# A change to a kernel

A Trainium2 kernel in raw Bass. Each change is traced through the code before it is run; then its result is given, and at the end why.

## The inputs

From the reference program:

~~~python
kernel_name = 'mk_conv_preact_d4_conv_nchw64_r2_ab813c'
~~~

The reference program's inputs, by name, type and shape:

~~~text
x: float32 [16, 32, 32, 32]
L0_conv_codebooks: float32 [8, 512, 32]
L1_conv_w_hidden: float32 [192, 32]
L1_conv_b_hidden: float32 [192]
L1_conv_w_dw: float32 [192, 3, 3]
L1_conv_b_dw: float32 [192]
L1_conv_w_proj: float32 [32, 64]
L1_conv_b_proj: float32 [32]
L1_conv_ln_w: float32 [64]
L1_conv_ln_b: float32 [64]
L2_conv_w_ud: float32 [32, 32, 9]
L2_conv_b_ud: float32 [32]
L2_conv_w_du: float32 [32, 32, 9]
L2_conv_b_du: float32 [32]
L2_conv_w_lr: float32 [32, 32, 9]
L2_conv_b_lr: float32 [32]
L2_conv_w_rl: float32 [32, 32, 9]
L2_conv_b_rl: float32 [32]
L3_conv_w_off: float32 [18, 32, 3, 3]
L3_conv_b_off: float32 [18]
L3_conv_g_gn_off: float32 [18]
L3_conv_b_gn_off: float32 [18]
L3_conv_w_dsc: float32 [32, 32, 9, 1]
L3_conv_b_dsc: float32 [32]
L3_conv_g_gn: float32 [32]
L3_conv_b_gn: float32 [32]
~~~

## The kernel

This version passes the check below. Parts that the changes do not touch are left out, as marked.

~~~python
from contextlib import ExitStack
import concourse.bass as bass
from concourse import mybir
F32 = mybir.dt.float32
BF16 = mybir.dt.bfloat16
F16 = mybir.dt.float16
U32 = mybir.dt.uint32
ALU = mybir.AluOpType
ACT = mybir.ActivationFunctionType
AX_X = mybir.AxisListType.X
P = 128
B, C, H, W = 16, 32, 32, 32
G = P // C
J = B // G
HW = H * W
BANK = 512
EPS = 1e-5
START = 1
NC, K = 8, 512
HALF = HW // 2
# ... lines 21 to 31 left out
WIDE = max(GROUPS)
MISC = 2 * WIDE
SPREAD, PICK = MISC, MISC + 1
FIRST_CONSTS = ("part_mask", "eps")
FAR = ("pool", "act", "act", "act")
KEPT = 4
# ... lines 38 to 40 left out
def prime(nc, semaphores):
    with nc.Block() as block:
        @block.sync
        def _(sp):
            for s in semaphores:
                sp.sem_inc(s, START)
def block_l0(nc, ps, X, io, const, w1):
    ident16, iota, eps = const["ident16"], const["iota"], const["eps"]
    minus_iota, one, block_ones = const["minus_iota"], const["one"], const["block_ones"]
    with ExitStack() as ctx:
        def t(name, shape, dt=F32):
            return ctx.enter_context(nc.sbuf_tensor("l0_" + name, shape, dt))
        semaphores = []
        def sem(name):
            semaphores.append(ctx.enter_context(nc.semaphore("l0_" + name)))
            return semaphores[-1]
# ... lines 57 to 59 left out
        std = t("std", [P, J])
        rstd = t("rstd", [P, J])
# ... lines 62 to 82 left out
        step = t("step", [P, KEPT, HALF])
# ... lines 84 to 101 left out
        s_gn = [sem("gn_first"), sem("gn_rest")]
        s_std = sem("std")
# ... lines 104 to 116 left out
        s_step = sem("step")
        s_middle = sem("middle_picked")
        s_off = sem("off_middle")
# ... lines 120 to 124 left out
        s_out = sem("out")
# ... lines 126 to 447 left out
            def normalise(j):
                for h in range(2):
                    at = j * HW + h * HALF
                    nc.vector.tensor_scalar(res[:, 2 * j + h, :], X[:, at:at + HALF], mv[:, j, 0:1],
                                            rstd[:, j:j + 1], ALU.subtract, ALU.mult).then_inc(s_res, 1)
# ... lines 453 to 470 left out
            nc.vector.scalar_tensor_tensor(out=csq_left[:], in0=csq[:], scalar=const["part_mask"][:, 0:1],
                                           in1=ps[:, 0, :], op0=ALU.mult, op1=ALU.add).then_inc(s_csq, 1)
# ... lines 473 to 477 left out
            nc.vector.scalar_tensor_tensor(out=csq_left[:], in0=csq[:], scalar=const["part_mask"][:, 1:2],
                                           in1=csq_left[:], op0=ALU.mult, op1=ALU.add).then_inc(s_csq, 1)
# ... lines 480 to 559 left out
PATCH = 8
PAIRS = H // PATCH
TOKT = HW // P
HID = 6 * C
QC = 2 * C
PADW = W + 2
TAPROWS = 3 * C + 4
PIX = PATCH * PATCH
PRODS = 4 + 4 * (PIX - 4) // 2
L1_WEIGHTS = ("l1_wh", "l1_wd", "l1_fa", "l1_fb", "l1_fc", "l1_lnw", "l1_lnb", "l1_wp", "l1_bp")
def block_l1(nc, ps, X, io, const, w1):
    ident, eps = const["ident"], const["eps"]
    with ExitStack() as ctx:
        def t(name, shape, dt=F32):
            return ctx.enter_context(nc.sbuf_tensor("l1_" + name, shape, dt))
        semaphores = []
        def sem(name):
            semaphores.append(ctx.enter_context(nc.semaphore("l1_" + name)))
            return semaphores[-1]
        stats = t("stats", [P, J, 2, 6])
        mv = t("mv", [P, J, 2])
        std = t("std", [P, J])
        rstd = t("rstd", [P, J])
        xpad = t("xpad", [P, J, H + 2, PADW])
        xt = t("xt", [P, 3, 3, HW])
        xi = t("xi", [TAPROWS, 3, G, HW])
# ... lines 586 to 603 left out
        s_gn = [sem("gn_first"), sem("gn_rest")]
        s_std = sem("std")
# ... lines 606 to 608 left out
        s_xi = [sem(f"xi{g}") for g in range(G)]
        s_conv = sem("conv")
# ... lines 611 to 623 left out
        s_out = sem("out")
# ... lines 625 to 628 left out
        def lay_tap(copy, n, j):
            kx, ky = divmod(n, 3)
            image = xpad[:, bass.ds(j, 1), ky:ky + H, kx:kx + W].rearrange("p j y x -> p (j y) x")
            src = image.rearrange("p (a r) (b c) -> p a b r c", r=PATCH, c=PATCH)
# ... lines 633 to 656 left out
        def _(pe):
            pe.wait_ge(s_wc, START + 1)
            pe.wait_ge(s_in, START + 16 * G)
            def conv(g, j, pairs):
                if pairs[0] == 0:
                    pe.wait_ge(s_xi[g], START + j * (16 * 3) + 16 * 3)
                for py in pairs:
# ... lines 664 to 667 left out
                    for u in range(2):
                        for ky in range(3):
                            at = P * (2 * py + u)
                            mm = pe.matmul(ps[:, py % 2, HID * u:HID * (u + 1)],
# ... lines 672 to 674 left out
            def dft(g, j, first):
# ... lines 676 to 680 left out
                for m, at in ((fa, 0), (fb, QC)):
                    for h in range(2):
                        rows = slice(PIX * h, PIX * (h + 1))
                        pe.matmul(ps[0:PRODS, 2 + 2 * h + (at > 0), :], m[rows, :],
                                  qkv[rows, g, :, at:at + QC], start=True, stop=True).then_inc(s_dft, 1)
            def inverse(g, j):
                pe.wait_ge(s_prod, START + j * (2 * G) + (2 * g + 2))
                for h in range(2):
                    mm = pe.matmul(ps[PIX * h:PIX * (h + 1), 4, :], fc[:], prod[:, h, :],
                                   start=True, stop=True)
                mm.then_inc(s_inv, 1)
            def turn(g, j, next_dft=True):
# ... lines 693 to 695 left out
                for py in range(PAIRS):
                    mm = pe.transpose(ps[:, 5, P * py:P * (py + 1)],
                                      y[3][:, 2 * py:2 * py + 2, :].rearrange("p t c -> p (t c)"), ident[:])
                mm.then_inc(s_tr, 1)
            def project(g, j):
# ... lines 701 to 705 left out
                for u in range(2):
                    rows = slice(QC * u, QC * (u + 1))
                    mm = pe.matmul(ps[C * g:C * g + C, 6 + u, :], wp[rows, :], yt[rows, :],
                                   start=True, stop=True)
                mm.then_inc(s_proj, 1)
            def quarter(j, prev, last):
                for g in range(G):
                    ahead = (g + 1, j) if g + 1 < G else None if last else (0, j + 1)
# ... lines 714 to 732 left out
        def _(act):
            for i, js in enumerate((range(1), range(1, J))):
                act.wait_ge(s_gn[i], START + 3 * len(js))
                nc.scalar.activation(std[:, js.start:js.stop], mv[:, js.start:js.stop, 1], ACT.Sqrt,
                                     bias=eps[:]).then_inc(s_std, 1)
# ... lines 738 to 753 left out
            def add_bias(j):
                act.wait_ge(s_proj, START + j * G + G)
                act.wait_ge(s_out, START + j * PAIRS)
                for u in range(2):
                    nc.scalar.activation(biased[:, u, :], ps[:, 6 + u, :], ACT.Identity,
                                         bias=bp[:]).then_inc(s_biased, 1)
            def quarter(j, prev, last):
                for g in range(G):
                    ahead = (g + 1, j) if g + 1 < G else None if last else (0, j + 1)
# ... lines 763 to 774 left out
                    nc.scalar.activation(pstd[:], vsum[:], ACT.Sqrt, bias=eps[:],
                                         scale=1.0 / QC).then_inc(s_pstd, 1)
# ... lines 777 to 812 left out
        def _(dve):
            for i, js in enumerate((range(1), range(1, J))):
                for j in js:
                    for h in range(2):
                        at = j * HW + h * HALF
# ... lines 818 to 837 left out
            def add_output(j):
                xj = X[:, bass.ds(j * HW, HW)].rearrange("p (a r b c) -> p b a r c", r=PATCH, b=PAIRS, c=PATCH)
                for u in range(2):
                    dve.wait_ge(s_biased, START + j * 2 + (u + 1))
                    src = biased[:, u, :].rearrange("p (a x r c) -> p x a r c", x=2, r=PATCH, c=PATCH)
                    for x in range(2):
                        nc.vector.tensor_tensor(xj[:, 2 * u + x], xj[:, 2 * u + x], src[:, x],
                                                ALU.add).then_inc(s_out, 1)
            def quarter(j, prev, last):
                for g in range(G):
                    for h in range(2):
                        dve.wait_ge(s_dft, START + j * (4 * G) + (4 * g + h + 3))
                        dve.wait_ge(s_qf, START + j * (2 * G) + (2 * g + h + 1))
                        nc.vector.tensor_tensor(prod[:, h, :], qf[:, h, :], ps[0:PRODS, 3 + 2 * h, :],
                                                ALU.mult).then_inc(s_prod, 1)
# ... lines 853 to 855 left out
                    nc.vector.tensor_reduce(msum[:], patches, AX_X, ALU.add).then_inc(s_ln, 1)
                    dve.wait_ge(s_ln, START + j * (G * LN_STEPS) + (base + 1))
                    nc.vector.tensor_scalar(mean[:], msum[:], 1.0 / QC, None, ALU.mult).then_inc(s_ln, 1)
                    dve.wait_ge(s_ln, START + j * (G * LN_STEPS) + (base + 2))
                    nc.vector.tensor_tensor(cen[:], patches, mean[:, :, None].to_broadcast([P, TOKT, QC]),
                                            ALU.subtract).then_inc(s_ln, 1)
                    dve.wait_ge(s_pool, START + j * (3 * G) + (3 * G) + (3 * g + 1))
                    nc.vector.tensor_reduce(vsum[:], sq[:], AX_X, ALU.add).then_inc(s_ln, 1)
                    if not last and g < 2:
                        for i in range(G):
                            dve.wait_ge(s_xi[i], START + j * (16 * 3) + 16 * 3)
# ... lines 867 to 869 left out
                    nc.vector.reciprocal(prstd[:], pstd[:]).then_inc(s_ln, 1)
                    dve.wait_ge(s_ln, START + j * (G * LN_STEPS) + (base + 5))
                    nc.vector.tensor_tensor(y[0][:], cen[:], prstd[:, :, None].to_broadcast([P, TOKT, QC]),
                                            ALU.mult).then_inc(s_ln, 1)
                    dve.wait_ge(s_pool, START + j * (3 * G) + (3 * G) + (3 * g + 2))
                    nc.vector.tensor_tensor(y[2][:], y[1][:], lnb[:, None, :].to_broadcast([P, TOKT, QC]),
                                            ALU.add).then_inc(s_ln, 1)
                    if g == 0 and prev is not None:
                        add_output(prev)
            quarter(0, None, False)
            with dve.Fori(0, J - 2) as prev:
                quarter(prev + 1, prev, False)
            quarter(J - 1, J - 2, True)
            add_output(J - 1)
            dve.wait_ge(s_out, START + PAIRS * J)
TAPS = 9
MARGIN = TAPS // 2
BLK = W // G
ROW = BLK + 2
# ... lines 889 to 903 stand in the diff
        rstd = t("rstd", [P, J])
        xn = t("xn", [P, J, HW])
        rows = t("rows", [P, H, B, ROW])
        columns = t("columns", [P, W, B, ROW])
        wt = t("wt", [P, DIRS, len(SHIFTS), P])
        bias = t("bias", [P, DIRS])
        s_in = sem("in")
        s_border = sem("border")
        s_gn = [sem("gn_first"), sem("gn_rest")]
        s_std = sem("std")
        s_xn = sem("xn")
        s_later = sem("later_weights")
        s_zero = sem("zero")
        s_turned = sem("turned")
        s_left = {e: sem("left_" + e) for e in ("act", "dve")}
# ... lines 919 to 936 stand in the diff
                b = J * n + 2 * half
                return z.rearrange("p (j y x) -> p j y x", j=2, y=H), \
                    rows[:, :, b:b + 2, 1:1 + BLK].rearrange("p y j x -> p j y x")
            first = 4 * BLK // 2 * half + n
            return z.rearrange("p (x b y) -> p x b y", x=BLK // 2, b=B), \
                columns[:, first:first + 4 * (BLK // 2 - 1) + 1:4, :, 1:1 + BLK]
        def leave(copy, e, turn, half, wait):
            wait(s_turned, START + 2 * turn + half + 1)
# ... lines 945 to 951 stand in the diff
            sp.dma_start(wt[:], io["l2_w"]).then_inc(s_in, 16)
            sp.dma_start(bias[:], io["l2_b"]).then_inc(s_in, 16)
            for name in L3_WEIGHTS:
# ... lines 955 to 960 stand in the diff
                for edge in (0, ROW - 1):
                    nc.gpsimd.memset(seq[:, :, :, edge:edge + 1], 0.0).then_inc(s_border, 1)
            pool.wait_ge(s_turned, START + 2)
            nc.gpsimd.memset(xz[:], 0.0).then_inc(s_zero, 1)
            pool.wait_ge(s_zero, START + 1)
        @block.tensor
        def _(pe):
            def part(n):
                return slice(C * n, C * n + C)
            def move(dst, n, q, moving):
                return pe.matmul(ps[part(q), dst, :], ident[part(n), part(n)], moving, start=True, stop=True)
            for half in range(2):
                pe.wait_ge(s_xn, START + 2 * half + 2)
                for q in range(G):
                    for g in range(G):
                        image = xn[part(g), 2 * half:2 * half + 2].rearrange("p j (y x q) -> p q j y x", q=G, x=BLK)
                        mm = move(2 * g + half, g, q, image[:, q])
                mm.then_inc(s_turned, 1)
            for e in s_left:
# ... lines 980 to 996 stand in the diff
                    for q in range(G):
                        at = 1 + BLK // 2 * half
                        mm = move(2 * q + half, q, r, rows[part(q), r::4, :, at:at + BLK // 2].rearrange("p y b x -> p x b y"))
                mm.then_inc(s_turned, 1)
# ... lines 1001 to 1007 stand in the diff
                    for r in range(G):
                        b = J * g + 2 * half
                        mm = move(2 * r + half, r, g, columns[part(r), :, b:b + 2, 1:1 + BLK].rearrange("p x j y -> p j y x"))
                mm.then_inc(s_turned, 1)
        @block.scalar
        def _(act):
            for half in range(2):
                act.wait_ge(s_gn[half], START + 6)
                nc.scalar.activation(std[:, 2 * half:2 * half + 2], mv[:, 2 * half:2 * half + 2, 1], ACT.Sqrt,
                                     bias=eps[:]).then_inc(s_std, 1)
            act.wait_ge(s_border, START + 4)
# ... lines 1019 to 1024 stand in the diff
            for half in range(2):
                js = range(2 * half, 2 * half + 2)
                for j in js:
                    for h in range(2):
                        at = j * HW + h * HALF
                        nc.vector.bn_stats(stats[:, j, h, :], X[:, at:at + HALF]).then_inc(s_gn[half], 1)
                dve.wait_ge(s_gn[half], START + 4)
                for j in js:
                    nc.vector.bn_aggr(mv[:, j, :], stats[:, j]).then_inc(s_gn[half], 1)
                dve.wait_ge(s_std, START + half + 1)
                nc.vector.reciprocal(rstd[:, js.start:js.stop], std[:, js.start:js.stop]).then_inc(s_gn[half], 1)
                dve.wait_ge(s_gn[half], START + 7)
                for j in js:
                    nc.vector.tensor_scalar(xn[:, j, :], X[:, j * HW:(j + 1) * HW], mv[:, j, 0:1], rstd[:, j:j + 1],
                                            ALU.subtract, ALU.mult).then_inc(s_xn, 1)
            dve.wait_ge(s_border, START + 4)
            for half in range(2):
                leave(nc.vector.tensor_copy, "dve", 0, half, dve.wait_ge)
            def step(d, i, parity, n):
                dve.wait_ge(s_z, START + n + 1)
                z = ps[:, parity, 0:P].rearrange("p (b x) -> p b x", b=B)
                row = line(d, current(d, i))
                nc.vector.scalar_tensor_tensor(out=row, in0=z, scalar=bias[:, d:d + 1], in1=row,
                                               op0=ALU.add, op1=ALU.max).then_inc(s_line, 1)
# ... lines 1049 to 1067 stand in the diff
EPITCH = W + 2 * MID
OFFC = SNAKE + 1
POINTS = [k for d in range(1, MID + 1) for k in (MID - d, MID + d)]
ITEMS = [(3, 0), (5, 0), (2, 0), (6, 0), (2, 1), (1, 0), (6, 1), (7, 0), (1, 1), (1, 2), (0, 0), (7, 1), (7, 2), (8, 0),
         (0, 1), (0, 2), (0, 3), (8, 1), (8, 2), (8, 3)]
# ... lines 1073 to 1075 left out
ROWS = H // 2
TERMS, SUMS, RAMPS, CUMS = 6, 6, 3, 2
SIDE, CUM, RAMP, ACC = 0, 1, 3, 6
PARTIALS = 2 * C
FIRST_OF = [next(n for n, it in enumerate(ITEMS) if it[0] == k) for k in POINTS]
LAST_OF = [max(n for n, it in enumerate(ITEMS) if it[0] == k) for k in POINTS]
RAMP_OF = {}
for _n, (_k, _m) in enumerate(ITEMS):
    for _e in range(2):
        if _m:
            RAMP_OF[2 * _n + _e] = len(RAMP_OF)
# ... lines 1087 to 1107 stand in the diff
        w_off, avg, cols, sums, part_mask, minus, w_dsc, stack = (w3[name] for name in L3_WEIGHTS)
        raw = t("raw", [P, 2, HW])
        stats = t("stats", [P, 2, 2, 6])
        mv = t("mv", [P, 2, 2])
        gstat = t("gstat", [P, 2, 8])
        off = t("off", [P, HW])
        left = t("left", [P, HW])
        rounded = t("rounded", [P, HW], BF16)
# ... lines 1116 to 1129 stand in the diff
        s_bend = sem("bend")
        s_conv = sem("conv")
        s_raw = [sem("raw_off"), sem("raw_out")]
        s_gs = [sem("gs_off"), sem("gs_out")]
# ... lines 1134 to 1139 stand in the diff
        s_cum = sem("cum")
        s_ramp = sem("ramp")
        s_term = sem("term")
        s_sum = sem("sum")
        s_used = sem("used")
        s_partial = sem("partial")
        s_joined = sem("joined")
        s_y = sem("y")
        s_out = sem("out")
        s_store = sem("store")
# ... lines 1150 to 1170 stand in the diff
                    sp.dma_start(out[J * g + j].rearrange("c h w -> c (h w)"),
                                 X[C * g:C * g + C, HW * j:HW * (j + 1)]).then_inc(s_store, 16)
            sp.wait_ge(s_store, START + 16 * G * J)
        @block.tensor
        def _(pe):
            def group_average(norm, j, a):
                pe.wait_ge(s_gs[norm], START + j * GS + (3 if a == 0 else 6))
# ... lines 1178 to 1191 stand in the diff
            def running_sum(p, c):
                j, h = divmod(p, 2)
                n = p * NP + c
# ... lines 1195 to 1201 stand in the diff
                    if LAST_OF[point] > FIRST_OF[point]:
                        pe.wait_ge(s_ramp, START + before * NR + RAMP_OF[2 * LAST_OF[point] + 1] + 1)
                pe.matmul(ps[:, CUM + n % CUMS, :], ones[:, c, :], parts[:, j % 2, HALF * h:HALF * (h + 1)],
                          start=True, stop=True).then_inc(s_cum, 1)
            def accumulate(operands, first, last):
                for q, (k, values) in enumerate(operands):
                    for r in range(2):
                        rows = slice(PARTIALS * r, PARTIALS * (r + 1))
                        mm = pe.matmul(grid(ps[PARTIALS * q:PARTIALS * (q + 1), ACC + r, :]), w_dsc[rows, k, rows],
                                       values(rows), start=first, stop=last, skip_group_check=True)
                return mm
            def terms(p, i):
# ... lines 1214 to 1216 left out
                operands = [(ITEMS[n][0], lambda rows, b=(p * NI + n) % SUMS: grid(isum[rows, b, :]))
                            for n in (2 * i, 2 * i + 1)]
                accumulate(operands, i == 0, i == NI // 2 - 1).then_inc(s_used, 1)
            def own_rows(p, o):
                j, h = divmod(p, 2)
                at = MID + ROWS * h
                accumulate([(k, lambda rows, k=k: xe[rows, j, at:at + ROWS, k:k + W]) for k in OWN[o]], False, False)
            def join(p):
                pe.wait_ge(s_partial, START + 2 * p + 2)
                for r in range(2):
# ... lines 1227 to 1236 stand in the diff
            for c in range(CUMS):
                running_sum(0, c)
            pe.wait_ge(s_edge, START + 4)
            for p in range(PASSES):
                j, h = divmod(p, 2)
                for i in range(NI // 2):
# ... lines 1243 to 1254 left out
                    if h == 0:
                        if i == 1 and j:
                            pe.wait_ge(s_raw[1], START + 2 * j - 1)
# ... lines 1258 to 1263 left out
                        if i == 3 and j + 1 < J:
                            if j:
                                pe.wait_ge(s_raw[1], START + 2 * j)
                            else:
                                pe.wait_ge(s_gstd[0], START + 1)
                        if i in (3, 4, 5) and j + 1 < J:
                            offset_conv(j + 1, 0, range(i - 3, i - 2))
                        if i == 7 and j + 1 < J:
                            pe.wait_ge(s_raw[0], START + 2 * j + 3)
                        if i in (7, 8) and j + 1 < J:
                            offset_conv(j + 1, 1, range(i - 7, i - 6))
# ... lines 1275 to 1291 left out
                    if i == NI // 2 - 1 and p + 1 < PASSES:
                        for c in range(CUMS, 2 * CUMS):
                            running_sum(p + 1, c)
                            if h == 0 and j + 1 < J and c == CUMS:
                                offset_conv(j + 1, 1, range(2, 3))
            pe.wait_ge(s_raw[1], START + PASSES - 1)
            join(PASSES - 1)
            for a in range(2):
# ... lines 1300 to 1320 stand in the diff
                nc.scalar.activation(gstat[:, norm, 2:3], ps[:, SIDE, 1:2], ACT.Sqrt,
# ... lines 1322 to 1338 stand in the diff
            def output(j):
                act.wait_ge(s_gs[1], START + j * GS + GS)
                if j:
                    act.wait_ge(s_out, START + j)
                nc.scalar.activation(y[:], raw[:, 1, :], ACT.Relu, bias=gstat[:, 1, 5:6],
                                     scale=gstat[:, 1, 4:5]).then_inc(s_y, 1)
            def copy_partial(p):
                act.wait_ge(s_used, START + (p + 1) * (NI // 2))
                if p:
                    act.wait_ge(s_joined, START + p)
                for r in range(2):
                    nc.scalar.copy(partial[:, r, :], ps[:, ACC + r, :]).then_inc(s_partial, 1)
# ... lines 1351 to 1359 stand in the diff
                    if m:
                        c = POINTS.index(k)
                        act.wait_ge(s_cum, START + p * NP + (c + 1))
                        act.wait_ge(s_term, START + p * NT + 2 * FIRST_OF[c] + 2)
                        for e, sign in enumerate((1.0, -1.0)):
# ... lines 1365 to 1368 left out
                            nc.scalar.activation(ps[:, RAMP + q % RAMPS, :], ps[:, CUM + (p * NP + c) % CUMS, :],
                                                 ACT.Relu, bias=minus[:, m:m + 1], scale=sign).then_inc(s_ramp, 1)
# ... lines 1371 to 1379 left out
                    if h == 1 and j + 1 < J:
# ... lines 1381 to 1384 left out
                        if n == 12:
                            offsets(j + 1)
                        if n == 15:
                            middle_part(j + 1)
# ... lines 1389 to 1401 left out
        def _(pool):
            a, b = MID, MID + W
            def extend(j):
# ... lines 1405 to 1409 left out
                pool.wait_ge(s_xe, START + j + 1)
                for i, (dst, src) in enumerate(edges):
                    if i == 2:
                        pool.wait_ge(s_edge, START + j * 4 + 2)
                    nc.gpsimd.tensor_copy(dst, src).then_inc(s_edge, 1)
            def slope(j):
                pool.wait_ge(s_edge, START + j * 4 + 4)
                nc.gpsimd.tensor_tensor(down[:, j % 2], xe[:, j, 1:, :], xe[:, j, :-1, :],
                                        ALU.subtract).then_inc(s_down, 1)
            def bow(j):
                pool.wait_ge(s_down, START + j + 1)
                nc.gpsimd.tensor_tensor(bend[:, j % 2], down[:, j % 2, 1:, :], down[:, j % 2, :-1, :],
                                        ALU.subtract).then_inc(s_bend, 1)
# ... lines 1423 to 1427 left out
            for p in range(PASSES):
                j, h = divmod(p, 2)
                for n in range(NI):
# ... lines 1431 to 1435 left out
                    nc.gpsimd.tensor_tensor(isum[:, it % SUMS, :], term[:, t0, :], term[:, t0 + 1, :],
                                            ALU.add).then_inc(s_sum, 1)
                    if j + 1 < J and n == 3:
                        slope(j + 1) if h == 0 else bow(j + 1)
                    if h == 1 and j and n == 19:
                        pool.wait_ge(s_y, START + j)
                        xj = X[:, (j - 1) * HW:j * HW]
# ... lines 1443 to 1463 stand in the diff
                if h == 1:
                    dve.wait_ge(s_gs[norm], START + j * GS + 2)
                    nc.vector.bn_aggr(mv[:, norm, :], stats[:, norm]).then_inc(s_gs[norm], 1)
            def spread_of(norm, j):
                g = gstat[:, norm, :]
                dve.wait_ge(s_gavg[norm], START + j * 2 + 1)
                nc.vector.tensor_scalar(g[:, 7:8], ps[:, SIDE, 0:1], -1.0, None, ALU.mult).then_inc(s_gs[norm], 1)
                dve.wait_ge(s_gs[norm], START + j * GS + 4)
                nc.vector.tensor_scalar(g[:, 0:1], mv[:, norm, 0:1], g[:, 7:8], None, ALU.add).then_inc(s_gs[norm], 1)
                dve.wait_ge(s_gs[norm], START + j * GS + 5)
                nc.vector.tensor_scalar(g[:, 1:2], g[:, 0:1], g[:, 0:1], mv[:, norm, 1:2],
                                        ALU.mult, ALU.add).then_inc(s_gs[norm], 1)
            def gain_of(norm, j):
                g = gstat[:, norm, :]
                dve.wait_ge(s_gstd[norm], START + j + 1)
                nc.vector.reciprocal(g[:, 3:4], g[:, 2:3]).then_inc(s_gs[norm], 1)
                dve.wait_ge(s_gs[norm], START + j * GS + 7)
                nc.vector.tensor_scalar(g[:, 4:5], g[:, 3:4], cols[:, 3 * norm + 1:3 * norm + 2], None,
                                        ALU.mult).then_inc(s_gs[norm], 1)
                dve.wait_ge(s_gs[norm], START + j * GS + 8)
# ... lines 1484 to 1502 stand in the diff
                    c = POINTS.index(k)
                    if n == 0 and h == 0:
                        dve.wait_ge(s_down, START + j + 1)
                    if n == ITEMS.index((2, 1)) and h == 0:
                        dve.wait_ge(s_bend, START + j + 1)
                    for e in range(2):
# ... lines 1509 to 1515 left out
                        dst = grid(term[:, q % TERMS, :])
                        if m == 0:
                            at = MID - e + ROWS * h
                            nc.vector.scalar_tensor_tensor(
                                out=dst, in0=grid(ps[:, CUM + (p * NP + c) % CUMS, :]), scalar=0.0,
                                in1=down[:, j % 2, at:at + ROWS, k:k + W], op0=ALU.min if e else ALU.max,
                                op1=ALU.mult).then_inc(s_term, 1)
                        else:
                            at = MID + (-m if e else m) - 1 + ROWS * h
                            nc.vector.scalar_tensor_tensor(
                                out=dst, in0=grid(ps[:, RAMP + (p * NR + RAMP_OF[2 * n + e]) % RAMPS, :]), scalar=1.0,
                                in1=bend[:, j % 2, at:at + ROWS, k:k + W], op0=ALU.mult,
                                op1=ALU.mult).then_inc(s_term, 1)
# ... lines 1529 to 1556 left out
            xj = X[:, (J - 1) * HW:J * HW]
            nc.vector.tensor_tensor(xj, xj, y[:], ALU.add).then_inc(s_out, 1)
            dve.wait_ge(s_out, START + J)
CONSTS = ["ident", "ident16", "iota", "eps", "minus_iota", "one", "block_ones", "part_mask", "minus_tiny"]
# ... lines 1561 to 1579 left out
def lay_out(inputs, np):
# ... lines 1581 to 1621 left out
        for k, shift in enumerate(SHIFTS):
# ... lines 1623 to 1642 left out
    w[:, :, :, :3 * OFFC] = three("w_off").transpose(3, 1, 2, 0)
# ... lines 1644 to 1649 left out
    for c, k in enumerate(POINTS):
        for i in range(k, MID) if k < MID else range(MID + 1, k + 1):
# ... lines 1652 to 1654 left out
    at = np.arange(P)
    a["l3_avg"] = np.stack([(at[:, None] // n == at[None, :] // n).astype(f) / f(n) for n in (2, 4)], axis=1)
# ... lines 1657 to 1659 left out
    a["l3_minus"] = np.tile(-np.arange(MID, dtype=f)[None], (P, 1))
    return {n: np.ascontiguousarray(v) for n, v in a.items()}
def build_program(nc, io, out):
    with ExitStack() as ctx:
        def t(name, shape, dt=F32):
            return ctx.enter_context(nc.sbuf_tensor(name, shape, dt))
        X = t("X", [P, J * HW])
        ps = ctx.enter_context(nc.psum_tensor("ps", [P, 8, BANK], F32))
        const = {name: t("c_" + name, list(io[name].shape), io[name].dtype) for name in CONSTS}
        with ExitStack() as early:
            w1 = {name: early.enter_context(nc.sbuf_tensor("w_" + name, list(io[name].shape), F32))
                  for name in L1_WEIGHTS}
# ... lines 1672 to 1680 stand in the diff
    from concourse.bass_utils import run_bass_kernel_spmd
    arrays = lay_out(inputs, np)
    nc = bacc.Bacc("TRN2", target_bir_lowering=False, num_devices=1)
    io = {n: nc.dram_tensor("in_" + n, a.shape, mybir.dt.from_np(a.dtype), kind="ExternalInput").ap()
          for n, a in arrays.items()}
    out = nc.dram_tensor("out", (B, C, H, W), F32, kind="ExternalOutput").ap()
    build_program(nc, io, out)
    r = run_bass_kernel_spmd(nc, [{"in_" + n: a for n, a in arrays.items()}], core_ids=[0])
    return r.results[0]["out"]
~~~

## The check

Each version is built for the chip and then run in the instruction-level simulator with its race detector on. The run must end, and the outputs must be finite and agree with the reference within bounds. A version can fail by a data race, a semaphore race, a deadlock, NaN or inf, wrong values, a read of memory that it has not written, or a refusal by the build. The simulator fills memory that was never written with NaN and refuses most reads of bytes that still belong to an earlier tile.

## Change 1, to the kernel above

~~~diff
--- before.py
+++ after.py
@@ -889,15 +889,22 @@
 SHIFTS = (-1, 0, 1)
 STEPS = H - 1
 DIRS = 4
-def block_l2(nc, ps, X, io, const, w3, xz):
+def load_columns(sp, xz, xi, j, s_xi):
+    flat = xz[:, j].rearrange("p y x -> p (y x)")
+    for at in (slice(0, UPPER), slice(UPPER, SHIFTED)):
+        for g in range(G):
+            for kx in range(3):
+                sp.dma_start(xi[C * kx:C * kx + C, g, at],
+                             flat[C * g:C * g + C, kx + at.start:kx + at.stop]).then_inc(s_xi, 16)
+def block_l2(nc, ps, X, io, const, w3, ahead, s_xi):
+    START = 0
     ident, eps = const["ident"], const["eps"]
+    xz, xi, xstats, xmv, xstd, xrstd = (ahead[name] for name in ("xz", "xi", "xstats", "xmv", "std", "rstd"))
     with ExitStack() as ctx:
         def t(name, shape, dt=F32):
             return ctx.enter_context(nc.sbuf_tensor("l2_" + name, shape, dt))
-        semaphores = []
         def sem(name):
-            semaphores.append(ctx.enter_context(nc.semaphore("l2_" + name)))
-            return semaphores[-1]
+            return ctx.enter_context(nc.semaphore("l2_" + name))
         stats = t("stats", [P, J, 2, 6])
         mv = t("mv", [P, J, 2])
         std = t("std", [P, J])
@@ -919,18 +926,19 @@
         s_z = sem("z")
         s_line = sem("line")
         s_out = sem("out")
+        s_next = sem("next_stats")
+        s_next_std = sem("next_std")
+        s_next_xz = sem("next_xz")
         def line(d, n, shift=0):
             seq = rows if d < 2 else columns
-            return seq[:, bass.ds(n, 1), :, 1 + shift:1 + shift + BLK].rearrange("p l b x -> p (l b) x")
-        def scan(eng, d, step):
-            step(d, 0, STEPS * d % 2, STEPS * d)
-            with eng.Fori(0, STEPS // 2) as pair:
-                for u in range(2):
-                    step(d, pair * 2 + (1 + u), (STEPS * d + 1 + u) % 2, pair * 2 + (1 + u + STEPS * d))
+            return seq[:, n, :, 1 + shift:1 + shift + BLK]
+        def scan(d, step):
+            for i in range(STEPS):
+                step(d, i, (STEPS * d + i) % 2, STEPS * d + i)
         def current(d, i):
-            return i + 1 if d % 2 == 0 else i * -1 + (STEPS - 1)
+            return i + 1 if d % 2 == 0 else STEPS - 1 - i
         def previous(d, i):
-            return i + 0 if d % 2 == 0 else i * -1 + STEPS
+            return i if d % 2 == 0 else STEPS - i
         def bank(turn, n, half):
             z = ps[:, 2 * n + half, :]
             if turn == 0:
@@ -945,7 +953,6 @@
             for n in ((0, 1) if e == "dve" else (2, 3)):
                 src, dst = bank(turn, n, half)
                 copy(dst, src).then_inc(s_left[e], 1)
-        prime(nc, semaphores)
         block = ctx.enter_context(nc.Block())
         @block.sync
         def _(sp):
@@ -955,6 +962,9 @@
                 sp.dma_start(w3[name][:], io[name]).then_inc(s_later, 16)
             sp.wait_ge(s_in, START + 32)
             sp.wait_ge(s_later, START + 16 * len(L3_WEIGHTS))
+            sp.wait_ge(s_zero, START + 1)
+            sp.wait_ge(s_next_xz, START + 1)
+            load_columns(sp, xz, xi, 0, s_xi)
         @block.gpsimd
         def _(pool):
             for seq in (rows, columns):
@@ -980,17 +990,19 @@
                 pe.wait_ge(s_left[e], START + 4)
             pe.wait_ge(s_in, START + 32)
             def step(d, i, parity, n):
-                z = ps[:, parity, 0:P].rearrange("p (b x) -> p b x", b=B)
-                if isinstance(i, int):
-                    pe.wait_ge(s_line, START + n + 1)
-                pe.matmul(z, ident[:], line(d, current(d, i)), start=True, stop=False)
+                outs = [slice(m, m + P // 2) for m in (0, P // 2)]
+                z = [ps[m, parity, 0:P].rearrange("p (b x) -> p b x", b=B) for m in outs]
+                pe.wait_ge(s_line, START + max(n, 1))
+                for u in range(2):
+                    pe.matmul(z[u], ident[:, outs[u]], line(d, current(d, i)), start=True, stop=False)
                 pe.wait_ge(s_line, START + n + 1)
                 for k, shift in enumerate(SHIFTS):
-                    mm = pe.matmul(z, wt[:, d, k, :], line(d, previous(d, i), shift), start=False,
-                                   stop=(k == len(SHIFTS) - 1))
+                    for u in range(2):
+                        mm = pe.matmul(z[u], wt[:, d, k, outs[u]], line(d, previous(d, i), shift), start=False,
+                                       stop=(k == len(SHIFTS) - 1))
                 mm.then_inc(s_z, 1)
             for d in range(2):
-                scan(pe, d, step)
+                scan(d, step)
             pe.wait_ge(s_line, START + 2 * STEPS + 1)
             for half in range(2):
                 for r in range(G):
@@ -1001,7 +1013,7 @@
             for e in s_left:
                 pe.wait_ge(s_left[e], START + 8)
             for d in range(2, DIRS):
-                scan(pe, d, step)
+                scan(d, step)
             pe.wait_ge(s_line, START + DIRS * STEPS + 1)
             for half in range(2):
                 for g in range(G):
@@ -1019,6 +1031,8 @@
             for turn in range(2):
                 for half in range(2):
                     leave(nc.scalar.copy, "act", turn, half, act.wait_ge)
+            act.wait_ge(s_next, START + 3)
+            nc.scalar.activation(xstd[:, 0:1], xmv[:, 0:1, 1], ACT.Sqrt, bias=eps[:]).then_inc(s_next_std, 1)
         @block.vector
         def _(dve):
             dve.sem_inc(s_line, 1)
@@ -1049,19 +1063,34 @@
             for e in s_left:
                 dve.wait_ge(s_left[e], START + 4)
             for d in range(2):
-                scan(dve, d, step)
+                scan(d, step)
             for half in range(2):
                 leave(nc.vector.tensor_copy, "dve", 1, half, dve.wait_ge)
             for e in s_left:
                 dve.wait_ge(s_left[e], START + 8)
             for d in range(2, DIRS):
-                scan(dve, d, step)
-            for half in range(2):
+                scan(d, step)
+            def add_output(half, r):
                 dve.wait_ge(s_turned, START + 4 + half + 1)
-                for r in range(G):
-                    xj = X[:, HW * 2 * half:HW * (2 * half + 2)].rearrange("p (j y r x) -> p r j y x", j=2, r=G, x=W)
-                    src = ps[:, 2 * r + half, :].rearrange("p (j y x) -> p j y x", j=2, x=W)
-                    nc.vector.tensor_tensor(xj[:, r], xj[:, r], src, ALU.add).then_inc(s_out, 1)
+                xj = X[:, HW * 2 * half:HW * (2 * half + 2)].rearrange("p (j y r x) -> p r j y x", j=2, r=G, x=W)
+                z = ps[:, 2 * r + half, :].rearrange("p (j y x) -> p j y x", j=2, x=W)
+                nc.vector.tensor_tensor(xj[:, r], xj[:, r], z, ALU.add).then_inc(s_out, 1)
+            for r in range(G):
+                add_output(0, r)
+            dve.wait_ge(s_out, START + G)
+            for h in range(2):
+                nc.vector.bn_stats(xstats[:, 0, h, :], X[:, h * HALF:(h + 1) * HALF]).then_inc(s_next, 1)
+            dve.wait_ge(s_next, START + 2)
+            nc.vector.bn_aggr(xmv[:, 0, :], xstats[:, 0]).then_inc(s_next, 1)
+            add_output(1, 0)
+            dve.wait_ge(s_next_std, START + 1)
+            nc.vector.reciprocal(xrstd[:, 0:1], xstd[:, 0:1]).then_inc(s_next, 1)
+            dve.wait_ge(s_next, START + 4)
+            dve.wait_ge(s_zero, START + 1)
+            nc.vector.tensor_scalar(xz[:, 0, 1:H + 1, 1:W + 1], X[:, 0:HW].rearrange("p (y x) -> p y x", x=W),
+                                    xmv[:, 0, 0:1], xrstd[:, 0:1], ALU.subtract, ALU.mult).then_inc(s_next_xz, 1)
+            for r in range(1, G):
+                add_output(1, r)
             dve.wait_ge(s_out, START + 2 * G)
 SNAKE = 9
 MID = SNAKE // 2
@@ -1087,21 +1116,18 @@
 NR = len(RAMP_OF)
 TERM_OF = {q: t for t, q in RAMP_OF.items()}
 SHIFTED = (H + 2) * PADW - 2
+UPPER = (ROWS + 2) * PADW
 OWN = ((0, 1), (2, 3), (4, 5), (6, 7), (8,))
 L3_WEIGHTS = ("l3_w_off", "l3_avg", "l3_cols", "l3_sums", "l3_part_mask", "l3_minus", "l3_w_dsc", "l3_stack")
-def block_l3(nc, ps, X, io, const, w3, xz, out):
+def block_l3(nc, ps, X, io, const, w3, ahead, s_xi, out):
+    START = 0
     eps = const["eps"]
+    xz, xi, xstats, xmv, std, rstd = (ahead[name] for name in ("xz", "xi", "xstats", "xmv", "std", "rstd"))
     with ExitStack() as ctx:
         def t(name, shape, dt=F32):
             return ctx.enter_context(nc.sbuf_tensor("l3_" + name, shape, dt))
-        semaphores = []
         def sem(name):
-            semaphores.append(ctx.enter_context(nc.semaphore("l3_" + name)))
-            return semaphores[-1]
-        xstats = t("xstats", [P, J, 2, 6])
-        xmv = t("xmv", [P, J, 2])
-        std = t("std", [P, J])
-        rstd = t("rstd", [P, J])
+            return ctx.enter_context(nc.semaphore("l3_" + name))
         xe = t("xe", [P, J, EPITCH, EPITCH])
         down = t("down", [P, 2, EPITCH - 1, EPITCH])
         bend = t("bend", [P, 2, EPITCH - 2, EPITCH])
@@ -1116,14 +1142,12 @@
         parts = t("parts", [P, 2, HW], BF16)
         ones = t("ones", [P, NP, P], BF16)
         y = t("y", [P, HW])
-        xi = t("xi", [3 * C, G, (H + 2) * PADW])
         term = t("term", [P, TERMS, HALF])
         isum = t("isum", [P, SUMS, HALF])
         partial = t("partial", [P, 2, HALF])
-        s_gn = [sem("gn_first"), sem("gn_rest")]
+        s_gn = sem("gn")
         s_std = sem("std")
         s_xz = sem("xz")
-        s_xi = sem("xi")
         s_xe = sem("xe")
         s_edge = sem("edge")
         s_down = sem("down")
@@ -1134,6 +1158,8 @@
         s_gavg = [sem("gavg_off"), sem("gavg_out")]
         s_gstd = [sem("gstd_off"), sem("gstd_out")]
         s_ones = sem("ones")
+        s_first_rounded = sem("first_rounded")
+        s_first_left = sem("first_left")
         s_rounded = sem("rounded")
         s_left = sem("left")
         s_off = sem("off")
@@ -1150,21 +1176,13 @@
         GS = 9
         def grid(ap):
             return ap.rearrange("p (y x) -> p y x", x=W)
-        prime(nc, semaphores)
         block = ctx.enter_context(nc.Block())
         @block.sync
         def _(sp):
-            def columns(j):
-                sp.wait_ge(s_xz, START + j + 1)
-                if j:
-                    sp.wait_ge(s_conv, START + 2 * j)
-                flat = xz[:, j].rearrange("p y x -> p (y x)")
-                for g in range(G):
-                    for kx in range(3):
-                        sp.dma_start(xi[C * kx:C * kx + C, g, :SHIFTED],
-                                     flat[C * g:C * g + C, kx:kx + SHIFTED]).then_inc(s_xi, 16)
-            for j in range(J):
-                columns(j)
+            for j in range(1, J):
+                sp.wait_ge(s_xz, START + j)
+                sp.wait_ge(s_conv, START + 2 * j)
+                load_columns(sp, xz, xi, j, s_xi)
             for j in range(J):
                 sp.wait_ge(s_out, START + j + 1)
                 for g in range(G):
@@ -1178,14 +1196,14 @@
                 pe.matmul(ps[:, SIDE, a:a + 1], avg[:, norm, :],
                           mv[:, norm, 0:1] if a == 0 else gstat[:, norm, 1:2],
                           start=True, stop=True).then_inc(s_gavg[norm], 1)
-            def offset_conv(j, h, kys):
+            def offset_conv(j, h, kys, bank=SIDE):
                 for ky in kys:
-                    if ky == 0 and h == 0:
-                        pe.wait_ge(s_xi, START + (j + 1) * (16 * 3 * G))
+                    if ky == 0:
+                        pe.wait_ge(s_xi, (2 * j + h + 1) * (16 * 3 * G))
                     for g in range(G):
                         at = (ky + ROWS * h) * PADW
                         rows = xi[:, g, at:at + ROWS * PADW].rearrange("p (y x) -> p y x", x=PADW)
-                        mm = pe.matmul(grid(ps[C * g:C * g + C, SIDE, :]), w_off[:, ky, :], rows[:, :, 0:W],
+                        mm = pe.matmul(grid(ps[C * g:C * g + C, bank, :]), w_off[:, ky, :], rows[:, :, 0:W],
                                        start=(ky == 0), stop=(ky == 2), skip_group_check=True)
                 if kys[-1] == 2:
                     mm.then_inc(s_conv, 1)
@@ -1195,7 +1213,7 @@
                 if c == 0:
                     if p == 0:
                         pe.wait_ge(s_ones, START + 1)
-                    pe.wait_ge(s_off, START + j + 1)
+                    pe.wait_ge(s_off, START + (1 if p == 0 else j + 2))
                 if n >= CUMS:
                     before, point = divmod(n - CUMS, NP)
                     pe.wait_ge(s_term, START + before * NT + 2 * FIRST_OF[point] + 2)
@@ -1227,10 +1245,8 @@
                     mm = pe.matmul(ps[PARTIALS * r:PARTIALS * (r + 1), SIDE, :], stack[:], partial[:, r, :],
                                    start=True, stop=True, skip_group_check=True)
                 mm.then_inc(s_joined, 1)
-            for h in range(2):
-                if h:
-                    pe.wait_ge(s_raw[0], START + h)
-                offset_conv(0, h, range(3))
+            offset_conv(0, 0, range(3))
+            offset_conv(0, 1, range(3), ACC)
             pe.wait_ge(s_raw[0], START + 2)
             for a in range(2):
                 group_average(0, 0, a)
@@ -1300,21 +1316,20 @@
                 group_average(1, J - 1, a)
         @block.scalar
         def _(act):
-            for i, js in enumerate((range(1), range(1, J))):
-                act.wait_ge(s_gn[i], START + 3 * len(js))
-                nc.scalar.activation(std[:, js.start:js.stop], xmv[:, js.start:js.stop, 1], ACT.Sqrt,
-                                     bias=eps[:]).then_inc(s_std, 1)
+            act.wait_ge(s_gn, START + 3 * (J - 1))
+            nc.scalar.activation(std[:, 1:], xmv[:, 1:, 1], ACT.Sqrt, bias=eps[:]).then_inc(s_std, 1)
             nc.scalar.copy(ones[:], sums[:]).then_inc(s_ones, 1)
             def copy_raw(norm, j, h):
                 if norm == 0:
                     act.wait_ge(s_conv, START + j * 2 + (h + 1))
                     if j and h == 0:
-                        act.wait_ge(s_off, START + j)
+                        act.wait_ge(s_off, START + j + 1)
                 else:
                     act.wait_ge(s_joined, START + j * 2 + (h + 1))
                     if j and h == 0:
                         act.wait_ge(s_y, START + j)
-                nc.scalar.activation(raw[:, norm, HALF * h:HALF * (h + 1)], ps[:, SIDE, :], ACT.Identity,
+                bank = ACC if norm == 0 and j == 0 and h == 1 else SIDE
+                nc.scalar.activation(raw[:, norm, HALF * h:HALF * (h + 1)], ps[:, bank, :], ACT.Identity,
                                      bias=cols[:, 3 * norm:3 * norm + 1]).then_inc(s_raw[norm], 1)
             def group_std(norm, j):
                 act.wait_ge(s_gavg[norm], START + j * 2 + 2)
@@ -1322,17 +1337,16 @@
                                      bias=eps[:]).then_inc(s_gstd[norm], 1)
             def offsets(j):
                 act.wait_ge(s_gs[0], START + j * GS + GS)
-                if j:
-                    act.wait_ge(s_off, START + j)
+                act.wait_ge(s_off, START + j + 1)
                 nc.scalar.activation(off[:], raw[:, 0, :], ACT.Tanh, bias=gstat[:, 0, 5:6],
                                      scale=gstat[:, 0, 4:5]).then_inc(s_rounded, 1)
-                act.wait_ge(s_rounded, START + 3 * j + 1)
+                act.wait_ge(s_rounded, START + 3 * j - 2)
                 nc.scalar.copy(rounded[:], off[:]).then_inc(s_rounded, 1)
             def middle_part(j):
-                act.wait_ge(s_left, START + 2 * j + 1)
+                act.wait_ge(s_left, START + 2 * j - 1)
                 nc.scalar.copy(rounded[:], left[:]).then_inc(s_rounded, 1)
             def all_parts(j):
-                act.wait_ge(s_left, START + 2 * j + 2)
+                act.wait_ge(s_left, START + 2 * j)
                 if j >= 2:
                     act.wait_ge(s_cum, START + (2 * j - 2) * NP)
                 nc.scalar.copy(parts[:, j % 2, :], off[:]).then_inc(s_off, 1)
@@ -1351,9 +1365,20 @@
             for h in range(2):
                 copy_raw(0, 0, h)
             group_std(0, 0)
-            offsets(0)
-            middle_part(0)
-            all_parts(0)
+            act.wait_ge(s_gs[0], START + GS)
+            halves = [slice(HALF * h, HALF * (h + 1)) for h in range(2)]
+            for at in halves:
+                nc.scalar.activation(off[:, at], raw[:, 0, at], ACT.Tanh, bias=gstat[:, 0, 5:6],
+                                     scale=gstat[:, 0, 4:5]).then_inc(s_first_rounded, 1)
+            for h, at in enumerate(halves):
+                act.wait_ge(s_first_rounded, START + h + 1)
+                nc.scalar.copy(rounded[:, at], off[:, at]).then_inc(s_first_rounded, 1)
+            for h, at in enumerate(halves):
+                act.wait_ge(s_first_left, START + h + 1)
+                nc.scalar.copy(rounded[:, at], left[:, at]).then_inc(s_first_rounded, 1)
+            for h, at in enumerate(halves):
+                act.wait_ge(s_first_left, START + h + 3)
+                nc.scalar.copy(parts[:, 0, at], off[:, at]).then_inc(s_off, 1)
             for p in range(PASSES):
                 j, h = divmod(p, 2)
                 for n, (k, m) in enumerate(ITEMS):
@@ -1443,21 +1468,23 @@
                         nc.gpsimd.tensor_tensor(xj, xj, y[:], ALU.add).then_inc(s_out, 1)
         @block.vector
         def _(dve):
-            for i, js in enumerate((range(1), range(1, J))):
-                for j in js:
-                    for h in range(2):
-                        at = j * HW + h * HALF
-                        nc.vector.bn_stats(xstats[:, j, h, :], X[:, at:at + HALF]).then_inc(s_gn[i], 1)
-                dve.wait_ge(s_gn[i], START + 2 * len(js))
-                for j in js:
-                    nc.vector.bn_aggr(xmv[:, j, :], xstats[:, j]).then_inc(s_gn[i], 1)
-                dve.wait_ge(s_std, START + i + 1)
-                nc.vector.reciprocal(rstd[:, js.start:js.stop], std[:, js.start:js.stop]).then_inc(s_gn[i], 1)
-                dve.wait_ge(s_gn[i], START + 3 * len(js) + 1)
-                for j in js:
-                    for dst, done in ((xz[:, j, 1:H + 1, 1:W + 1], s_xz), (xe[:, j, MID:MID + H, MID:MID + W], s_xe)):
-                        nc.vector.tensor_scalar(dst, grid(X[:, j * HW:(j + 1) * HW]), xmv[:, j, 0:1],
-                                                rstd[:, j:j + 1], ALU.subtract, ALU.mult).then_inc(done, 1)
+            def normalise(j, dst, done):
+                nc.vector.tensor_scalar(dst, grid(X[:, j * HW:(j + 1) * HW]), xmv[:, j, 0:1],
+                                        rstd[:, j:j + 1], ALU.subtract, ALU.mult).then_inc(done, 1)
+            normalise(0, xe[:, 0, MID:MID + H, MID:MID + W], s_xe)
+            for j in range(1, J):
+                for h in range(2):
+                    at = j * HW + h * HALF
+                    nc.vector.bn_stats(xstats[:, j, h, :], X[:, at:at + HALF]).then_inc(s_gn, 1)
+            dve.wait_ge(s_gn, START + 2 * (J - 1))
+            for j in range(1, J):
+                nc.vector.bn_aggr(xmv[:, j, :], xstats[:, j]).then_inc(s_gn, 1)
+            dve.wait_ge(s_std, START + 1)
+            nc.vector.reciprocal(rstd[:, 1:], std[:, 1:]).then_inc(s_gn, 1)
+            dve.wait_ge(s_gn, START + 3 * (J - 1) + 1)
+            for j in range(1, J):
+                normalise(j, xz[:, j, 1:H + 1, 1:W + 1], s_xz)
+                normalise(j, xe[:, j, MID:MID + H, MID:MID + W], s_xe)
             def moments(norm, j, h):
                 dve.wait_ge(s_raw[norm], START + j * 2 + (h + 1))
                 nc.vector.bn_stats(stats[:, norm, h, :], raw[:, norm, HALF * h:HALF * (h + 1)]).then_inc(s_gs[norm], 1)
@@ -1484,19 +1511,23 @@
                 nc.vector.tensor_scalar(g[:, 5:6], g[:, 4:5], g[:, 7:8], cols[:, 3 * norm + 2:3 * norm + 3],
                                         ALU.mult, ALU.add).then_inc(s_gs[norm], 1)
             def first_left(j):
-                dve.wait_ge(s_rounded, START + 3 * j + 2)
+                dve.wait_ge(s_rounded, START + 3 * j - 1)
                 nc.vector.scalar_tensor_tensor(out=left[:], in0=rounded[:], scalar=part_mask[:, 0:1], in1=off[:],
                                                op0=ALU.mult, op1=ALU.add).then_inc(s_left, 1)
             def second_left(j):
-                dve.wait_ge(s_rounded, START + 3 * j + 3)
+                dve.wait_ge(s_rounded, START + 3 * j)
                 nc.vector.scalar_tensor_tensor(out=off[:], in0=rounded[:], scalar=part_mask[:, 1:2], in1=left[:],
                                                op0=ALU.mult, op1=ALU.add).then_inc(s_left, 1)
             for h in range(2):
                 moments(0, 0, h)
             spread_of(0, 0)
             gain_of(0, 0)
-            first_left(0)
-            second_left(0)
+            halves = [slice(HALF * h, HALF * (h + 1)) for h in range(2)]
+            for a, (src, dst) in enumerate(((off, left), (left, off))):
+                for h, at in enumerate(halves):
+                    dve.wait_ge(s_first_rounded, START + 2 * a + h + 3)
+                    nc.vector.scalar_tensor_tensor(out=dst[:, at], in0=rounded[:, at], scalar=part_mask[:, a:a + 1],
+                                                   in1=src[:, at], op0=ALU.mult, op1=ALU.add).then_inc(s_first_left, 1)
             for p in range(PASSES):
                 j, h = divmod(p, 2)
                 for n, (k, m) in enumerate(ITEMS):
@@ -1672,9 +1703,12 @@
             block_l0(nc, ps, X, io, const, w1)
             block_l1(nc, ps, X, io, const, w1)
         w3 = {name: t("w_" + name, list(io[name].shape), F32) for name in L3_WEIGHTS}
-        xz = t("l3_xz", [P, J, H + 2, PADW])
-        block_l2(nc, ps, X, io, const, w3, xz)
-        block_l3(nc, ps, X, io, const, w3, xz, out)
+        ahead = {"xz": t("l3_xz", [P, J, H + 2, PADW]), "xi": t("l3_xi", [3 * C, G, (H + 2) * PADW]),
+                 "xstats": t("l3_xstats", [P, J, 2, 6]), "xmv": t("l3_xmv", [P, J, 2]),
+                 "std": t("l3_std", [P, J]), "rstd": t("l3_rstd", [P, J])}
+        s_xi = ctx.enter_context(nc.semaphore("l3_xi"))
+        block_l2(nc, ps, X, io, const, w3, ahead, s_xi)
+        block_l3(nc, ps, X, io, const, w3, ahead, s_xi, out)
 def kernel(**inputs):
     import numpy as np
     import concourse.bacc as bacc
~~~

### Trace

1. The diff, in order.
 - `load_columns` is new: 24 DMAs per `j` (two column ranges × `G` × 3) into `xi`, on `s_xi`.
 - `block_l2`/`block_l3`: `START = 0`, `prime` gone; `xz`, `xi`, `xstats`, `xmv`, `std`, `rstd` come from `ahead`.
 - l2 `scan` is unrolled; PE `step` splits M into two 64-column halves with an earlier wait on `s_line`.
 - The l2 tail computes image 0's statistics and `xz[:, 0]` (`s_next`, `s_next_std`, `s_next_xz`), and SP starts loading `xi`.
 - l3: `offset_conv` waits per half on `s_xi`; the second half of j=0 uses bank `ACC`; `s_off`, `s_rounded`, `s_left` are recounted; j=0 is split by halves on `s_first_rounded` and `s_first_left`; `s_gn` becomes one semaphore.
 - `build_program` allocates `ahead` and `s_xi`.

2. START. Does zero break a wait? All l2 and l3 waits on local semaphores are written as `START + n`, so both sides shift together. The old code added exactly one to each semaphore in `prime`, so it relied on a zero beginning too. `dve.sem_inc(s_line, 1)` remains, so `s_line` is 1 before step 0 and n+2 after step n. Consistent.

3. PE `step`. The first pair now waits `max(n, 1)`.
 - Step n reuses bank n%2, last read by the DVE in step n-2, whose completion gives `s_line` = n. Enough.
 - It also reads `current(d, i)`. At d=1, i=0, n=31 the line is 30, written in d=0 at i=29, n=29; completion gives 31, the awaited value. At d=3, n=93: column 30 came from n=91, completion 93. At the middle trip n=10, line 11 has not been touched in d=0.
 - The last step, n=123, waits 123 and then 124 before reading the previous line. n=0 and n=62 also follow the `s_left` waits of 4 and 8.

4. The split matmul. `outs` are 0:64 and 64:128; `ident[:, outs[u]]` is [128, 64], the moving operand [128, 16, 8], the output [64, 16, 8]. The Trainium skill's PSUM page says `first_mm` clears the bank over the quadrants written, so u=0 clears quadrants 0-1 and u=1 clears 2-3. Neither erases the other's group. Matmuls complete in program order on TensorE, so the single `s_z` increment on the last one covers both halves.

5. The l2 tail. Half 0 covers j=0 and 1; four additions raise `s_out` to 4 = `G`, and `bn_stats` waits for that. `s_next` goes 1, 2 (stats), 3 (aggregate; ACT waits 3), 4 (reciprocal; DVE waits 4). The write to `xz[:, 0]` waits `s_zero` ≥ 1 after the memset. SP waits `s_zero` and `s_next_xz` before it reads. Producers precede readers throughout.

6. `xi` extents. `UPPER` = 18·34 = 612, `SHIFTED` = 34·34 − 2 = 1154. Half 0, ky=2 begins at 68 and its 16 rows end at 612: all inside the first range. Half 1, ky=2 begins at 612; its last used element is 612 + 15·34 + 31 = 1153, below 1154. The source end is 2 + 1154 = 1156, the image's size. No unwritten byte is read once the right transfers have landed.

7. Which transfers does the wait on `s_xi` certify? `load_columns` issues 12 DMAs for `slice(0, UPPER)` and then 12 for `slice(UPPER, SHIFTED)`, back to back, each `.then_inc(s_xi, 16)`, with no wait between. PE does `pe.wait_ge(s_xi, (2 * j + h + 1) * (16 * 3 * G))`.
 - j=0, h=0: wait 192; the total in flight raises the value to 384.
 - j=1, h=0: wait 576; the batch runs from 384 to 768.
 - j=3, h=0: wait 1344; the batch runs from 1152 to 1536.
 The h=1 waits (384, 768, 1536) are full totals and sound.

8. Can 192 be made of other increments? Each transfer has 32 partitions, so it spreads over 16 engines, which finish independently. The Trainium skill's DMA page says that completion is not FIFO per issuing engine, and that two in-flight DMAs sharing one semaphore let a later DMA's early engine completions fill the count. An engine ahead of the others can post increments for second-range transfers while another still owes some for the first. PE then reads `xi` columns 0..611 with part not landed. The removed `columns(j)` waited for all 12 transfers and could not issue the next batch before `s_conv` showed the convolutions done, so its count was unambiguous. Does the gap between blocks close it? For j=0 the printed SP code of l2 ends at `load_columns` with no wait on `s_xi`; for j=1..3 no block boundary lies between. Nothing closes it.

9. Bank `ACC` for j=0. PE writes bank 6 while ACT reads `SIDE`, bank 0, so they differ. `pe.wait_ge(s_raw[0], START + 2)` precedes `group_average`, and thus every accumulation, so both raw copies are finished before bank 6 or `SIDE` is reused.

10. Recounts.
 - `s_off` gets 2 for j=0 and one more per j, so after `all_parts(j)` it is j+2. `copy_raw` and `offsets` for j wait j+1; `running_sum` waits 1 for p=0, 2 for p=1, 3 for j=1.
 - `s_rounded` for j=1: tanh makes 1 (wait 3j−2 = 1), copy 2 (`first_left` waits 2), middle 3 (`second_left` waits 3). For j=3: 7, 8, 9.
 - `s_left`: waits 2j−1 and 2j, giving 1 and 2 for j=1.
 - j=0: `s_first_rounded` 1, 2 tanh, 3, 4 copies, 5, 6 middle; the DVE waits 3, 4, 5, 6. `s_first_left` 1..4 against ACT's 1, 2, 3, 4.
 - `s_gn`: 6 stats, 9 aggregates, 10 reciprocal, against waits 6, 9, 10.
 No cycle appears: ACT waits `s_gn` before `ones`, and the DVE reaches 9 without ACT.

11. Lifetime of `ahead`. `xi` costs 4·1156·4 = 18,496 bytes per partition and is now live during l2, when the l1 weights are already released. The l2 buffers shown (`X`, `xn`, `rows`, `columns`, `wt`, `xz`) come to about 97 KiB; adding `xi` leaves ample room. `s_xi` is allocated outside both blocks, so it keeps its count between them.

12. Weighing. The scan, the recounts and the split chains hold. The one open place is the h=0 wait on `s_xi`, a threshold halfway through 24 concurrent DMAs on one semaphore, met in every j. The ambiguity of the count is in the program itself; the stale read follows only on some schedules. The expected first report is therefore a semaphore race on `s_xi` at the first convolution of l3. Some doubt remains, since a checker that treated one queue's transfers as ordered would accept it.

Verdict before the run: it fails with a semaphore race (chance of passing: 22 in 100).

### Result

The version failed with a semaphore race.

~~~text
SemaphoreRace: PE (I-13437) waits for semaphore $178 l3_xi >= 192, which can be met by SP (I-11596) (incremented it to 16), SP (I-11597) (incremented it to 32), SP (I-11598) (incremented it to 48), SP (I-11599) (incremented it to 64), SP (I-11600) (incremented it to 80), SP (I-11601) (incremented it to 96), SP (I-11602) (incremented it to 112), SP (I-11603) (incremented it to 128), SP (I-11604) (incremented it to 144), SP (I-11605) (incremented it to 160), SP (I-11606) (incremented it to 176), SP (I-11607) (incremented it to 192) and also by SP (I-11608) (incremented it to 208), SP (I-11609) (incremented it to 224), SP (I-11610) (incremented it to 240), SP (I-11611) (incremented it to 256), SP (I-11612) (incremented it to 272), SP (I-11613) (incremented it to 288), SP (I-11614) (incremented it to 304), SP (I-11615) (incremented it to 320), SP (I-11616) (incremented it to 336), SP (I-1161
~~~

## Trying a fix

Steps 7 and 8 found this: PE's wait on `l3_xi` for 192 can be filled by I-11608 onward, the second range's transfers; the message is cut in that list. A repair can count each range separately. Two semaphores cover every `j` and keep both batches in flight.

~~~diff
--- before.py
+++ after.py
@@ -892,9 +892,9 @@
 def load_columns(sp, xz, xi, j, s_xi):
     flat = xz[:, j].rearrange("p y x -> p (y x)")
-    for at in (slice(0, UPPER), slice(UPPER, SHIFTED)):
+    for half, at in enumerate((slice(0, UPPER), slice(UPPER, SHIFTED))):
         for g in range(G):
             for kx in range(3):
                 sp.dma_start(xi[C * kx:C * kx + C, g, at],
-                             flat[C * g:C * g + C, kx + at.start:kx + at.stop]).then_inc(s_xi, 16)
+                             flat[C * g:C * g + C, kx + at.start:kx + at.stop]).then_inc(s_xi[half], 16)
 def block_l2(nc, ps, X, io, const, w3, ahead, s_xi):
     START = 0
@@ -1200,5 +1200,5 @@
                 for ky in kys:
                     if ky == 0:
-                        pe.wait_ge(s_xi, (2 * j + h + 1) * (16 * 3 * G))
+                        pe.wait_ge(s_xi[h], (j + 1) * (16 * 3 * G))
                     for g in range(G):
                         at = (ky + ROWS * h) * PADW
@@ -1707,5 +1707,5 @@
                  "xstats": t("l3_xstats", [P, J, 2, 6]), "xmv": t("l3_xmv", [P, J, 2]),
                  "std": t("l3_std", [P, J]), "rstd": t("l3_rstd", [P, J])}
-        s_xi = ctx.enter_context(nc.semaphore("l3_xi"))
+        s_xi = [ctx.enter_context(nc.semaphore(f"l3_xi{h}")) for h in range(2)]
         block_l2(nc, ps, X, io, const, w3, ahead, s_xi)
         block_l3(nc, ps, X, io, const, w3, ahead, s_xi, out)
~~~

Each semaphore gains exactly 192 per image, so every wait is a full total. The next batch follows `s_conv` at 2j, after both PE waits for the previous image. The second half also reads columns 544 to 611, covered by the earlier first-range wait on PE. One more semaphore is needed, with room likely under 256 (the number on the core, of which some are reserved). The remaining risk is a second fault in left-out lines or in the recounted chains, which traced consistently. Chance of passing: 86 in 100.

The patched version passed the check.

The pass confirms that `s_xi[h]`, waited for up to its full total of 192 per image, closes the race; the patched version was not run on a chip. The patch cures the fault. It adds no wait and takes one more semaphore: the two ranges stay in flight together, and the first half's convolution still need not wait for the second range. "Room likely under 256" is a guess, as left-out lines also allocate; the build accepted it.

## Why change 1 failed

The rule comes from the Trainium skill's DMA page: when two DMAs in flight share a semaphore, a later one's early engine completions can fill the count. That page reports stale reads on trn2 from it, so a chip can read `xi` before its data has landed, on some schedules.

Before the change all loads also shared one `s_xi`, but PE waited for the whole batch, and `sp.wait_ge(s_conv, START + 2 * j)` held back the next one.

The trace in hindsight. The forecast was right. Steps 7 and 8 decided it.

Step 8 is false where it says "The removed `columns(j)` waited for all 12 transfers": that function waits only on `s_xz` and `s_conv`; the wait for the 12 was PE's `pe.wait_ge(s_xi, START + (j + 1) * (16 * 3 * G))`. Step 11's "about 97 KiB" recounts to 98,368 bytes, about 96 KiB; nothing rests on it.

The result settles step 12's doubt: the checker does not take the transfers of one issuing engine to complete in the order of their issue. The patched version keeps the scan, the recounts and the `ACC` bank and passes, which supports steps 3, 4, 9 and 10.

To carry over. When a change cuts one DMA batch into parts that are waited for separately, check whether a later part can be in flight on the same semaphore. A threshold below the total issued does not say which part has landed, unless the later parts' increments are ordered after the wait or after the increments that it counts.
